# A change to a kernel

A Trainium2 kernel in raw Bass for eight cores. Each change is traced through the code before it is run; then its result is given, and at the end why.

## The inputs

From the reference program:

~~~python
kernel_name = 'mk_conv_preact_d2_conv_nchw512_e6a6fe'
~~~

The reference program's inputs, by name, type and shape, before any split over the cores:

~~~text
x: float32 [16, 512, 64, 64]
L0_conv_K_w: float32 [49, 512]
L0_conv_K_b: float32 [49]
L0_conv_conv0_w: float32 [512, 512]
L0_conv_conv0_b: float32 [512]
L0_conv_ln_w: float32 [512, 7, 7]
L0_conv_ln_b: float32 [512, 7, 7]
L0_conv_conv1_w: float32 [512, 512]
L0_conv_conv1_b: float32 [512]
L1_conv_WA: float32 [128, 512]
L1_conv_bA: float32 [128]
L1_conv_WB: float32 [128, 512]
L1_conv_bB: float32 [128]
L1_conv_WV: float32 [128, 512]
L1_conv_bV: float32 [128]
L1_conv_WR: float32 [512, 128]
L1_conv_bR: float32 [512]
~~~

## The kernel

This version passes the check below. Parts that the changes do not touch are left out, as marked.

~~~python
from contextlib import ExitStack
import concourse.bass as bass
from concourse import mybir
F32 = mybir.dt.float32
F16 = mybir.dt.float16
ALU = mybir.AluOpType
ACT = mybir.ActivationFunctionType
AX = mybir.AxisListType
P = 128
CORES = 8
BATCH_ALL, C, H, W = 16, 512, 64, 64
B = BATCH_ALL // CORES
HW = H * W
CT = C // P
K = 7
KK = K * K
SV, SH = 8, 4
PHASES = SV * SH
AV, AH = H // SV, W // SH
PIX = AV * AH
PHASED = PHASES * 2 * PIX
CHUNK = 512
CHUNKS = HW // CHUNK
GC = P // PHASES
PACK = CHUNK // PIX
PC = GC * PACK
PACKS = C // PC
PPT = P // PC
PAIR = 2
PAIRS = PACKS // PAIR
NT = HW // P
EB, FB = 2, 3
SROW = 12
ROWS = EB * SV
RROW = 2 * ROWS * SROW
# ... lines 36 to 43 left out
ADDS = SH
GROUP = C // 32
MID = C // 4
QKV = 3 * MID
EPS = 1e-5
K_SCALE = 256.0
W_SCALE = 32.0
F_SCALE = 8.0
X_RING, R_RING, T_RING, Y_RING, B_RING = 3, 3, 2, 2, 4
OUTS = CT * CHUNKS
O_RING, O_LEAD = 8, 5
XS_SIZE = 4096
LAST_OUT = 2
RAW_SLOTS = 6
NR = 4
LAG = 4
AHEAD = 3
ADD_AT, MEASURE_AT = 5, 6
POOL_ADDS = 2
MEAN_AT, VAR_AT = 2 * PPT - 1, 2 * PPT + 2
Y_HALF = PPT // 2
Y_FIRST, Y_SECOND = PPT - 2, PPT + 1
HIGHS_AT = {2 * PPT + 3 + m: (m,) for m in range(CHUNKS)} | {
# ... lines 67 to 78 stand in the diff
        return before + (t + 1 if i == 0 else 1)
    return before + (CT if i == 0 else 1) + t + 1
def tile_at(k, position):
    t, n = divmod(k - position, PPT)
    return t if n == 0 and t >= 0 else None
def qkv_bank(nt):
    return EARLY_BANK if nt == NR else nt % NR
# ... lines 86 to 91 left out
class Chain:
    def __init__(self, eng, sem):
        self.eng, self.sem, self.n = eng, sem, 0
    def after(self, ins):
        self.step(ins)
        self.eng.wait_ge(self.sem, self.n)
    def step(self, ins):
        self.n += 1
        ins.then_inc(self.sem, 1)
def conv_attention_program(nc, x, KwT, Kb, c0T, c0b, lnw, lnb, c1T, c1b, w1T, b1, WRT, bR, out):
    with ExitStack() as ctx:
        def sb(name, shape, dt):
            return ctx.enter_context(nc.sbuf_tensor(name, shape, dt))
        def sem(name):
            return ctx.enter_context(nc.semaphore(name))
        X = sb("X", [P, CT, HW], F32)
        N = sb("N", [P, CT * NROW], F16)
        YN = sb("YN", [P, HW], F32)
        CW = YN[:, :].bitcast(F16).rearrange("p (l h t o) -> p l h t o", l=2, h=2, t=CT)
        CWD = nc.dram_tensor("conv_weights", [P, 2 * HW], F16)
        V = YN[:, :]
        W1 = N[:, CT * PHASED:CT * PHASED + 2 * CT * QKV]
        W1h, W1l = (W1[:, k * CT * QKV:(k + 1) * CT * QKV].rearrange("p (t o) -> p t o", t=CT) for k in range(2))
        WR = N[:, CT * PHASED + 2 * CT * QKV:CT * PHASED + 2 * CT * QKV + 2 * C].bitcast(F32)
        assert CT * PHASED + 2 * CT * QKV + 2 * C <= CT * NROW
        S_AT, S_RING = PHASED, 2
        T1_AT = S_AT + S_RING * SREC
        assert T1_AT + PACK * TOEP <= (CT - 1) * PHASED
        W1f = N[:, (CT - 1) * PHASED:(CT - 1) * PHASED + 2 * CT * QKV].bitcast(F32).rearrange("p (t k) -> p t k", t=CT)
        XS = sb("XS", [P, XS_SIZE], F16)
        XT = XS[:, 0:NR * 2 * C].rearrange("p (r n) -> p r n", r=NR)
        GT = XS[:, 0:2 * C].bitcast(F32)
        GD = XS[:, 2 * C:2 * C + 2 * MID].bitcast(F32)
        RAW = sb("RAW", [P, (R_RING - 1) * PAIR * PACK * RROW], F16)
        ARENA = PACK * TOEP + PAIR * PACK * RROW
        TW = sb("TW", [P, ARENA], F16)
        YS = sb("YS", [P, Y_RING, CHUNK], F32)
        CWf = RAW[:, 0:2 * CT * C].bitcast(F32).rearrange("p (t o) -> p t o", t=CT)
        raw = RAW[:, :]
# ... lines 131 to 136 stand in the diff
        FRD = nc.dram_tensor("filters", [C, SREC], F16)
        ND = nc.dram_tensor("normalized", [C, NROW], F16)
        YD = nc.dram_tensor("convolved", [C, HW], F32)
        X1D = nc.dram_tensor("layer0", [C, HW], F32)
        layer0 = X1D.ap().rearrange("(t p) n -> p t n", p=P)
# ... lines 142 to 144 left out
        EX = arena[:, 2 * NT * KK:4 * NT * KK].rearrange("p (n h k) -> p n h k", h=2, k=KK)
        TB = arena[:, 0:NR * 2 * QKV].bitcast(F32).rearrange("p (r n) -> p r n", r=NR)
        AE = arena[:, NR * 2 * QKV:NR * 4 * QKV].bitcast(F32).rearrange("p (r n) -> p r n", r=NR)
        tail = max(4 * NT * KK, NR * 4 * QKV)
        assert tail + 4 * CHUNK <= ARENA and Y_RING == 2 and NR == 4
        XN = [YS[:, 0, :], YS[:, 1, :],
              arena[:, tail:tail + 2 * CHUNK].bitcast(F32), arena[:, tail + 2 * CHUNK:tail + 4 * CHUNK].bitcast(F32)]
        XN1 = [N[:, CT * PHASED - (r + 1) * 2 * CHUNK:CT * PHASED - r * 2 * CHUNK].bitcast(F32) for r in range(NR)]
        xs_used = X_RING * PACK * XROW
        assert xs_used + 2 * CT * KK <= XS_SIZE
        FH, FL = (XS[:, k:k + CT * KK].rearrange("p (t k) -> p t k", t=CT) for k in (xs_used, xs_used + CT * KK))
        KTh, KTl = sb("KTh", [P, CT, KK], F16), sb("KTl", [P, CT, KK], F16)
# ... lines 157 to 162 stand in the diff
        GM = sb("GM", [P, P], F32)
        ONE = sb("ONE", [P, P], F32)
        GSEL, QM, SCM = sb("GSEL", [P, P], F32), sb("QM", [P, P // GC], F32), sb("SCM", [P, C // GC], F32)
        F0, F1 = sb("F0", [P, CT, KK], F32), sb("F1", [P, CT, KK], F32)
        ST = sb("ST", [P, CT, 8, 6], F32)
        MV = sb("MV", [P, CT, 2], F32)
        NS = sb("NS", [P, 6, CT], F32)
        NRM = sb("NRM", [P, 2, CT], F32)
        MX4 = F1
        MX, MC, DG = sb("MX", [P, KK], F32), sb("MC", [P, 1], F32), sb("DG", [P, KK], F32)
        SE, RD = sb("SE", [P, KK], F32), sb("RD", [P, KK], F32)
        SCR = F0[:, :, :].rearrange("p t k -> p (t k)")[:, 0:C // GC]
        SC, RSC = sb("SC", [P, CT], F32), sb("RSC", [P, CT], F32)
        MC4 = RSC[:, :]
        NM, SS, RR = (sb(n, [P, NR, 2], F32) for n in ("NM", "SS", "RR"))
        bank = [ctx.enter_context(nc.psum_tensor(f"bank{k}", [P, 512], F32)) for k in range(8)]
        half = [b[:, :].bitcast(F16) for b in bank]
# ... lines 180 to 184 left out
        x1_in = [sem(f"x1_in{s}") for s in range(O_RING)]
        out_stored = [sem(f"out_stored{s}") for s in range(O_RING)]
# ... lines 187 to 195 left out
        xn_ready, hi_ready, lo_ready = sem("xn_ready"), sem("hi_ready"), sem("lo_ready")
# ... lines 197 to 212 left out
        raw_first, raw_in = sem("raw_first"), [sem(f"raw_in{k}") for k in range(R_RING)]
# ... lines 214 to 217 left out
        toep_ready = sem("toep_ready")
        pack_done = sem("pack_done")
        ys_ready = sem("ys_ready")
        y_out = [sem(f"y_out{k}") for k in range(Y_RING)]
        y_in = sem("y_in")
# ... lines 223 to 228 stand in the diff
        block = ctx.enter_context(nc.Block())
        def apart(eng):
            eng.sem_inc(turnstile, 1)
        def rows(t, k):
            return bass.AP(X, t * HW + (k + SV // 2) % SV * W, [[CT * HW, P], [SV * W, AV], [1, W]])
        def by_column(v):
            return v.rearrange("p (n v) -> p v n", v=SH)
        def plane(layer, t, q, lo):
            if layer == 0:
                return (t * PHASES + q) * XROW + lo * XPART + (AH if q < PHASES // 2 else 0)
            return t * PHASED + (q * 2 + lo) * PIX
        def phased(layer, t, k, lo):
            return bass.AP(N, plane(layer, t, k * SH, lo),
# ... lines 242 to 251 left out
        def pixels(layer, t, nt, lo):
            return bass.AP(N, plane(layer, t, nt, lo), [[CT * NROW, P], [1, PIX]])
# ... lines 254 to 267 left out
        def y_in_place(p0, p1, g):
            return bass.AP(YN, (p0 * PC + g) * HW, [[GC * HW, (p1 - p0) * PACK], [HW // SV, SV], [1, HW // SV]])
        def y_landed(i, t):
            return (i * (2 * CT + 1) + 2 * t + 2 + (t == CT - 1)) * GC * 16
        def y_stored(t, p0, p1, g):
            return bass.AP(YD, (t * P + p0 * PC) * HW + g * SH * PIX,
                           [[P * PIX, (p1 - p0) * PACK], [GC * SH * PIX, SV], [1, SH * PIX]])
        def uses(ring, k, of=PACKS):
# ... lines 276 to 278 left out
        def _(sp):
# ... lines 280 to 285 left out
            def fetch(i, k):
                t, j = divmod(k, CHUNKS)
                sp.wait_ge(out_stored[k % O_RING], (i * (OUTS // O_RING) + k // O_RING + 1) * 16)
                sp.dma_start(STG[k % O_RING], layer0[:, t, j * CHUNK:(j + 1) * CHUNK]
                             ).then_inc(x1_in[k % O_RING], 16)
            for r in range(O_RING):
                sp.sem_inc(out_stored[r], 16)
# ... lines 293 to 300 left out
            def image(i, more):
# ... lines 302 to 317 left out
                if i == 0:
# ... lines 319 to 322 left out
                    sp.dma_start(CWD.ap(), YN[:, :].bitcast(F16)).then_inc(cw_stored, 16)
                else:
                    sp.wait_ge(o_done, (i + 1) * OUTS)
                    sp.dma_start(YN[:, :].bitcast(F16), CWD.ap()).then_inc(cw_in, 16)
# ... lines 327 to 330 left out
                def fetch_x(k):
                    if k >= X_RING:
                        sp.wait_ge(pack_done, i * PACKS + k - X_RING + 1)
# ... lines 334 to 336 left out
                def fetch_filters(n):
                    if n >= R_RING:
                        sp.wait_ge(toep_ready, (i * PACKS + (n - R_RING + 1) * PAIR) * GC)
                    for g in range(GC):
                        for h in range(2):
                            if n == 0:
                                sp.dma_start(filters_in_slot(1, 1, g, h), filters_stored(1, 1, g)).then_inc(raw_in[0], 16)
                            else:
                                sp.dma_start(filters_in_slot(n * PAIR, PAIR, g, h), filters_stored(n * PAIR, PAIR, g)
                                             ).then_inc(raw_in[n % R_RING], 16)
# ... lines 347 to 353 left out
                store_filters(0, 0, PAIR * PC, fr_first_stored)
                store_filters(0, PAIR * PC, P, fr_stored[0])
                sp.wait_ge(raw_zeroed, (i + 1) * 2)
                apart(sp)
                sp.wait_ge(fr_first_stored, (i + 1) * 16)
                for g in range(GC // 2):
                    for h in range(2):
                        sp.dma_start(filters_in_slot(0, 1, g, h), filters_stored(0, 1, g)).then_inc(raw_first, 16)
                for k in range(PACKS):
                    if k in FR_STORE_AT:
                        store_filters(FR_STORE_AT.index(k) + 1, 0, P, fr_stored[FR_STORE_AT.index(k) + 1])
                    ahead = k + PAIR
                    if k == 0:
                        fetch_filters(0)
                        sp.wait_ge(fr_stored[0], (i + 1) * 16)
                        apart(sp)
                    if k % PAIR == 0 and ahead < PACKS:
                        if ahead % PPT == 0:
                            sp.wait_ge(fr_stored[ahead // PPT], (i + 1) * 16)
                            apart(sp)
                        fetch_filters(ahead // PAIR)
                    if k >= X_RING:
                        fetch_x(k)
                    if k == PPT + 7:
# ... lines 378 to 401 stand in the diff
                        dst = out[i, t * P:(t + 1) * P, j * CHUNK:(j + 1) * CHUNK]
                        sp.dma_start(dst, STG[k % O_RING]).then_inc(out_stored[k % O_RING], 16)
                        if O_RING <= k + O_LEAD < OUTS:
                            fetch(i, k + O_LEAD)
                else:
                    for k in range(0, OUTS, LAST_OUT):
                        t, j = divmod(k, CHUNKS)
                        sp.wait_ge(o_added, (i + 1) * OUTS + k + LAST_OUT)
                        at = slice(j * CHUNK, (j + LAST_OUT) * CHUNK)
# ... lines 411 to 414 left out
            for r in range(O_RING):
                sp.wait_ge(out_stored[r], ((B - 1) * (OUTS // O_RING) + 1) * 16)
            sp.wait_ge(last_stored, OUTS // LAST_OUT * 16)
        @block.gpsimd
        def _(pool):
            n = 0
            def put(ins):
                nonlocal n
                n += 1
                ins.then_inc(pool_const, 1)
                pool.wait_ge(pool_const, n)
            put(pool.memset(ID[:, :], 0.0))
            put(pool.affine_select(out=ID[:, :], in_=ID[:, :], compare_op=ALU.not_equal, fill=1.0, base=0,
                                   pattern=[[-1, P]], channel_multiplier=1))
            put(pool.tensor_copy(IDh[:, :], ID[:, :]))
            put(pool.memset(ONE[:, :], 1.0))
            for m, size, wide, value in ((GM, GROUP, GROUP, 1.0 / GROUP),):
                v = m[:, :].rearrange("p (a b) -> p a b", b=wide)
                put(pool.memset(m[:, :], value))
                put(pool.affine_select(out=v, in_=v, compare_op=ALU.is_ge, fill=0.0, base=0,
                                       pattern=[[-size, P // size], [0, wide]], channel_multiplier=1))
# ... lines 436 to 441 stand in the diff
                if ph == 0:
                    pool.wait_ge(norm_ready, scales(i, 1, t))
                    apart(pool)
                if m >= NR and m != (CT - 1) * CHUNKS:
                    pool.wait_ge(lo_ready, i * 32 + m - NR + 1)
                    apart(pool)
                pool.tensor_scalar(slot(m), piece(t, ph), NRM[:, 0, t:t + 1], NRM[:, 1, t:t + 1],
                                   ALU.mult, ALU.add).then_inc(xn_ready, 1)
            def normalize0(i, k):
                ph, t = tile_of(i, k)
                if k >= NR:
                    pool.wait_ge(lo0_ready[1], i * 16 + (k - NR) // 2 + 1)
                    apart(pool)
                pool.tensor_scalar(XN[k % NR].rearrange("p (a w) -> p a w", w=W), rows(t, ph), NRM[:, 0, t:t + 1],
                                   NRM[:, 1, t:t + 1], ALU.mult, ALU.add).then_inc(xn0_ready[1], 1)
            def low0(i, k):
                ph, t = tile_of(i, k)
                pool.wait_ge(hi0_ready, i * 32 + k + 1)
                pool.tensor_tensor(phased(0, t, ph, 1), by_column(XN[k % NR]), phased(0, t, ph, 0),
                                   ALU.subtract).then_inc(lo0_ready[1], 1)
            def low(i, m):
                t, ph = divmod(m, CHUNKS)
                pool.tensor_tensor(phased(1, t, ph, 1), by_tile(slot(m)), phased(1, t, ph, 0),
                                   ALU.subtract).then_inc(lo_ready, 1)
            def add_last_tile(i):
                add(i, CT - 1, range(SH - 1, SH))
            def add(i, t, cols):
                pool.wait_ge(y_in, y_landed(i, t))
                apart(pool)
                for c in cols:
                    xv, yv = residual(t, c)
                    pool.tensor_tensor(xv, xv, yv, ALU.add).then_inc(x1_added, 1)
            def scaled(i, nt):
# ... lines 475 to 477 left out
                pool.tensor_scalar(AE[:, s, 2 * MID:], AE[:, s, 2 * MID:], RR[:, s, 1:2], None, ALU.mult).then_inc(v_scaled, 1)
# ... lines 479 to 482 left out
            def split_image(i):
# ... lines 484 to 490 left out
                for a in range(0, whole, run):
                    pool.wait_ge(norm_ready, scales(i, 0, a // CHUNKS))
                    apart(pool)
                    if i:
                        pool.wait_ge(lo_ready, i * 32)
# ... lines 496 to 505 left out
            def image(i, more):
                pool.wait_ge(nd_stored, (2 * i + 1) * CT * 16)
                apart(pool)
                pool.wait_ge(t_done, (i + 1) * NT)
                pool.memset(N[:, S_AT:S_AT + S_RING * SREC].bitcast(F32), 0.0).then_inc(s_zeroed, 1)
                for r in range(RAW_SLOTS):
                    pool.wait_ge(out_stored[r], (i * (OUTS // O_RING) + 1) * 16)
                    apart(pool)
                if i == 0:
                    pool.wait_ge(cw_split, 2)
                    apart(pool)
                pool.memset(RAW[:, :].bitcast(F32), 0.0).then_inc(raw_zeroed, 1)
                pool.wait_ge(filters_done, (i + 1) * NT)
                apart(pool)
                pool.wait_ge(mx_in, i * 3 + 3)
                pool.memset(TW[:, 0:PACK * TOEP].bitcast(F32), 0.0).then_inc(t_zeroed, 1)
                pool.memset(TW[:, PACK * TOEP:ARENA].bitcast(F32), 0.0).then_inc(raw_zeroed, 1)
                pool.memset(N[:, T1_AT:T1_AT + PACK * TOEP].bitcast(F32), 0.0).then_inc(t_zeroed, 1)
# ... lines 524 to 526 left out
                apart(pool)
                normalize(i, 0)
                for m in range(SHARED):
                    normalize(i, m + 1)
                    pool.wait_ge(xn_ready, i * 32 + m + 1)
# ... lines 532 to 538 stand in the diff
                for m in range(before_add, (CT - 1) * CHUNKS + NR):
                    normalize(i, m)
                for nt in range(NT):
                    if nt < CHUNKS - NR:
                        normalize(i, (CT - 1) * CHUNKS + NR + nt)
# ... lines 544 to 548 left out
            def conv_weights(layer):
                h, l = (CW[:, layer, lo, :, :] for lo in range(2))
                pool.wait_ge(c_in, (layer + 1) * 16)
                pool.tensor_scalar(CWf, CWf, K_SCALE, None, ALU.mult).then_inc(cw_high, 1)
# ... lines 553 to 555 left out
                pool.tensor_tensor(l, CWf, h, ALU.subtract).then_inc(cw_split, 1)
# ... lines 557 to 563 left out
        def _(act):
            act.wait_ge(pool_const, POOL_CONST)
            roots = 0
            def root(t0, n):
                nonlocal roots
                roots += 1
                act.wait_ge(var_ready, roots)
                act.activation(NS[:, 3, t0:t0 + n], NS[:, 2, t0:t0 + n], ACT.Sqrt).then_inc(root_ready, 1)
            def normal(o, x, t):
                return act.activation(o, x, ACT.Identity, scale=NRM[:, 0, t:t + 1], bias=NRM[:, 1, t:t + 1])
            def high(i, m):
                t, ph = divmod(m, CHUNKS)
                if ph == 0:
                    act.wait_ge(norm_ready, scales(i, 1, t))
                    if t == CT - 1:
                        apart(act)
                        act.wait_ge(lo_ready, i * 32 + m)
                normal(phased(1, t, ph, 0), by_tile(piece(t, ph)), t).then_inc(hi_ready, 1)
# ... lines 582 to 586 left out
            def high0(i, k):
                ph, t = tile_of(i, k)
                act.wait_ge(xn0_ready[pool_normalizes(k)], normalized(i, k))
                act.activation(phased(0, t, ph, 0), by_column(XN[k % NR]), ACT.Copy).then_inc(hi0_ready, 1)
            def transposed(i, nt):
# ... lines 592 to 594 left out
                if nt == 2:
                    act.wait_ge(out_stored[6], (i * (OUTS // O_RING) + 1) * 16)
                act.activation(XT[:, nt % NR, :], half[T_BANK[nt % NR]], ACT.Copy).then_inc(t_read[0], 1)
            def split_image(i):
                whole = CT * CHUNKS
                run = CHUNKS if i == 0 else whole
                for a in range(0, whole, run):
# ... lines 602 to 605 left out
                    if a == 0:
# ... lines 607 to 609 left out
                        if i:
                            act.wait_ge(lo_ready, i * 32)
# ... lines 612 to 626 left out
            def image(i, more):
                transposed(i, 0)
                transposed(i, 2)
                for j in range(4):
# ... lines 631 to 634 left out
                    act.activation(EX[:, at, 0, :], LG[:, at, :], ACT.Copy).then_inc(eh_ready, 1)
# ... lines 636 to 639 left out
                act.activation(SCM[:, :], bank[5][:, 0:C // GC], ACT.Copy).then_inc(sc_ready, 1)
# ... lines 641 to 647 left out
                def fetch_y(t, p0, p1, groups):
                    for s in range(Y_RING):
                        stored = i * PACKS + t * PPT + p1
                        act.wait_ge(y_out[s], (stored + Y_RING - 1 - s) // Y_RING * 16)
                        apart(act)
                    for g in groups:
                        act.dma_start(y_in_place(p0, p1, g), y_stored(t, p0, p1, g)).then_inc(y_in, 16)
                for k in range(PACKS):
                    c, s = i * PACKS + k, k % Y_RING
                    act.wait_ge(pack_done, c + 1)
                    if c >= Y_RING:
                        act.wait_ge(y_out[s], (c // Y_RING) * 16)
                    for grp in range(PACK):
                        at, n = slice(grp * PIX, (grp + 1) * PIX), k * PACK + grp
                        act.activation(YS[:, s, at], bank[k % B_RING][:, at], ACT.Copy,
                                       scale=SCM[:, n:n + 1]).then_inc(ys_ready, 1)
                    act.wait_ge(ys_ready, (c + 1) * PACK)
                    act.dma_start(bass.AP(YD, k * PC * HW, [[PIX, P], [P * PIX, PACK], [1, PIX]]),
                                  YS[:, s, :].rearrange("p (g n) -> p g n", g=PACK)).then_inc(y_out[s], 16)
                    if tile_at(k, Y_FIRST) is not None:
                        if k < PPT and i == 0:
                            act.wait_ge(cw_stored, 16)
                            apart(act)
                        act.wait_ge(x1_added, (i * CT + tile_at(k, Y_FIRST) + 1) * ADDS)
# ... lines 672 to 679 stand in the diff
                        if m == CHUNKS:
                            for u in range(CT):
                                act.wait_ge(fr_stored[u], (i + 1) * 16)
                                apart(act)
# ... lines 684 to 694 stand in the diff
                    act.activation(AE[:, s, 0:MID], TB[:, s, 0:MID], ACT.Copy, scale=RR[:, s, 0:1]).then_inc(a_scaled, 1)
                def v_out(q):
                    act.wait_ge(v_done, i * NT + 4 * q + 4)
                    act.activation(YN[:, q * CHUNK:(q + 1) * CHUNK], bank[5 + q % 2][:, :], ACT.Copy).then_inc(v_read, 1)
                for nt in range(NT):
                    s = nt % NR
                    if nt < CHUNKS - AHEAD:
                        high(i, (CT - 1) * CHUNKS + AHEAD + nt)
# ... lines 703 to 705 left out
                    for m in range(2):
                        at = slice((m + 1) * MID, (m + 2) * MID)
                        act.activation(AE[:, s, at], TB[:, s, at], ACT.Exp, bias=NM[:, s, m:m + 1],
# ... lines 709 to 715 left out
                if more:
                    root(0, CT)
# ... lines 718 to 725 left out
        def _(v):
            ch = Chain(v, dve)
            v.sem_inc(x1_added, ADDS)
            v.sem_inc(o_added, OUTS)
            v.wait_ge(pool_const, POOL_CONST)
# ... lines 731 to 739 left out
            def mean_in(t0, n):
# ... lines 741 to 747 left out
                v.sem_inc(stats_in, 1)
            def spread_in(t0, n, avg):
# ... lines 750 to 756 left out
                v.sem_inc(stats_in, 1)
# ... lines 758 to 770 left out
            def scale_out(t0, n):
# ... lines 772 to 775 left out
                v.sem_inc(norm_ready, 1)
# ... lines 777 to 784 left out
            def low0(i, k):
                ph, t = tile_of(i, k)
                v.wait_ge(hi0_ready, i * 32 + k + 1)
                v.tensor_tensor(phased(0, t, ph, 1), by_column(XN[k % NR]), phased(0, t, ph, 0),
                                ALU.subtract).then_inc(lo0_ready[k % 2], 1)
            def low(i, m):
# ... lines 791 to 794 left out
                v.tensor_tensor(phased(1, t, ph, 1), by_tile(slot(m)), phased(1, t, ph, 0),
                                ALU.subtract).then_inc(lo_ready, 1)
            def logits(i, j):
                v.wait_ge(lg_done, i * 4 + j + 1)
                v.scalar_tensor_tensor(
                    out=LG[:, j * 8:(j + 1) * 8, :], in0=bank[LG_BANK[i > 0][j]][:, 0:8 * KK].rearrange("p (n k) -> p n k", k=KK),
                    scalar=1.0 / K_SCALE, in1=KB[:, :].unsqueeze(1).to_broadcast([P, 8, KK]),
                    op0=ALU.mult, op1=ALU.add).then_inc(lg_read, 1)
# ... lines 803 to 807 left out
            def transposed(i, nt):
# ... lines 809 to 811 left out
                if nt == 3:
                    v.wait_ge(out_stored[7], (i * (OUTS // O_RING) + 1) * 16)
# ... lines 814 to 831 left out
            def first_image():
# ... lines 833 to 836 left out
                v.sem_inc(kt_split, 1)
# ... lines 838 to 857 left out
            def image(i, more):
# ... lines 859 to 861 left out
                v.sem_inc(mx_in, 1)
# ... lines 863 to 866 left out
                v.sem_inc(mx_in, 1)
                v.wait_ge(mx_pe, i * 3 + 2)
                for j in range(5):
                    at = slice(j * 8, (j + 1) * 8)
                    if j < 4:
                        v.tensor_tensor(LG[:, at, :], LG[:, at, :], bank[5][:, 0:KK].unsqueeze(1).to_broadcast([P, 8, KK]),
                                        ALU.subtract).then_inc(lg_shifted, 1)
                    if j >= 1:
                        at = slice((j - 1) * 8, j * 8)
                        v.wait_ge(eh_ready, i * 4 + j)
                        v.tensor_tensor(EX[:, at, 1, :], LG[:, at, :], EX[:, at, 0, :], ALU.subtract).then_inc(el_ready, 1)
# ... lines 878 to 880 left out
                v.sem_inc(mx_in, 1)
# ... lines 882 to 889 left out
                v.tensor_tensor(FH[:, :, :], acc, RD[:, :].unsqueeze(1).to_broadcast([P, CT, KK]), ALU.mult).then_inc(f_in, 1)
                ch.after(v.tensor_tensor(F0[:, :, :], acc, RD[:, :].unsqueeze(1).to_broadcast([P, CT, KK]), ALU.mult))
                v.wait_ge(f_in, i * 4 + 1)
                v.tensor_tensor(FL[:, :, :], F0[:, :, :], FH[:, :, :], ALU.subtract).then_inc(f_in, 1)
# ... lines 894 to 900 left out
                v.sem_inc(stats_in, 1)
# ... lines 902 to 908 left out
                v.tensor_scalar(FH[:, :, :], F1[:, :, :], 0.0, F_SCALE, ALU.max, ALU.mult).then_inc(f_in, 1)
                ch.after(v.tensor_scalar(F0[:, :, :], F1[:, :, :], 0.0, F_SCALE, ALU.max, ALU.mult))
                v.wait_ge(f_in, i * 4 + 3)
                v.tensor_tensor(FL[:, :, :], F0[:, :, :], FH[:, :, :], ALU.subtract).then_inc(f_in, 1)
# ... lines 913 to 934 left out
                ch.after(v.tensor_tensor(SCR.rearrange("p (t n) -> p t n", t=CT),
                                         QM[:, :].unsqueeze(1).to_broadcast([P, CT, P // GC]),
                                         SC[:, :].unsqueeze(2).to_broadcast([P, CT, P // GC]), ALU.mult))
                v.sem_inc(sc_in, 1)
                spread_taps(1)
                def build(k):
                    n = k // PAIR
                    if k == 0:
                        v.wait_ge(raw_first, (i + 1) * 2 * GC * 16)
                    elif k == 1 or k % PAIR == 0:
                        per_image, used = uses(R_RING, n, PAIRS)
                        v.wait_ge(raw_in[n % R_RING], (i * per_image + used + 1) * 2 * GC * 16)
                    if k < T_RING:
                        v.wait_ge(t_zeroed, i * 2 + k + 1)
                    else:
                        v.wait_ge(pack_done, i * PACKS + k - T_RING + 1)
                    home, rp, r_at = raw_slot(k)
                    into, tp, t_at = toeplitz(k)
                    for g in range(GC):
                        v.tensor_copy(
                            bass.AP(into, g * PHASES * tp + t_at + g * SH,
                                    [[tp, PHASES], [TOEP, PACK], [ROWS * GC * SH, 2 * FB], [GC * SH, ROWS], [1, SH]]),
                            bass.AP(home, g * PHASES * rp + r_at,
                                    [[rp, PHASES], [RROW, PACK], [SH, 2 * FB], [2 * SROW, ROWS], [1, SH]])
                        ).then_inc(toep_ready, 1)
                def add(t, cols):
                    for c in cols:
                        xv, yv = residual(t, c)
# ... lines 963 to 968 stand in the diff
                        measure(t, k)
                for k in range(PACKS):
                    build(k)
                    t, n = divmod(k, PPT)
                    if k in SPREAD_TAPS_AT:
                        spread_taps(SPREAD_TAPS_AT[k])
                    if t:
# ... lines 976 to 982 left out
                        if n == PPT - 1 and t == CT - 1:
                            measure_x1(t - 1, range(CHUNKS))
                    if tile_at(k, MEAN_AT) is not None:
                        mean_in(tile_at(k, MEAN_AT), 1)
                    if tile_at(k, VAR_AT - 1) is not None:
                        spread_in(tile_at(k, VAR_AT - 1), 1, 1.0)
                    if tile_at(k, VAR_AT) is not None:
                        variance(tile_at(k, VAR_AT), 1, 1.0)
                    if tile_at(k, VAR_AT + 1) is not None:
                        scale_out(tile_at(k, VAR_AT + 1), 1)
                    if k == 2 * PPT + 2:
                        v.wait_ge(w1_in, (i + 1) * 32)
                        ch.step(v.tensor_scalar(W1h, W1f, W_SCALE, None, ALU.mult))
                    if k == 2 * PPT + 3:
# ... lines 997 to 1002 stand in the diff
                    low(i, m)
                variance(CT - 2, 1, 1.0)
                for m in range(SHARED + LOWS_MEANWHILE, SHARED + 2 * LOWS_MEANWHILE):
                    low(i, m)
                scale_out(CT - 2, 1)
                for m in range(SHARED + 2 * LOWS_MEANWHILE, (CT - 2) * CHUNKS + LOWS_EARLY):
# ... lines 1009 to 1012 left out
                def lows_meanwhile(step):
                    a = (CT - 2) * CHUNKS + LOWS_EARLY + step * LOWS_MEANWHILE
                    for m in range(a, min(a + LOWS_MEANWHILE, (CT - 1) * CHUNKS)):
                        low(i, m)
                norm(CT - 1, 1, lows_meanwhile)
                for m in range((CT - 1) * CHUNKS, (CT - 1) * CHUNKS + AHEAD):
# ... lines 1019 to 1021 left out
                    v.wait_ge(exp_done, (i * NT + nt + 1) * 2)
                    v.reciprocal(RR[:, s, :], SS[:, s, :]).then_inc(rr_ready, 1)
                measures = [(t, k) for t in range(CT) for k in range(CHUNKS)] if more else []
                for nt in range(NT):
                    s = nt % NR
# ... lines 1027 to 1033 stand in the diff
                                    negate=True).then_inc(nm_ready, 1)
                    if nt < CHUNKS - AHEAD:
                        low(i, (CT - 1) * CHUNKS + AHEAD + nt)
                    if nt >= 1:
                        sums(nt - 1)
# ... lines 1039 to 1041 left out
                    if more and nt == X_MEAN_AT:
                        assert not measures
# ... lines 1044 to 1050 left out
                ch.after(v.tensor_copy(GD, bank[4][:, 0:MID]))
                v.sem_inc(gt_in, 1)
# ... lines 1053 to 1055 left out
                ch.after(v.tensor_copy(GT, bank[7][:, :]))
                v.sem_inc(gt_in, 1)
                def add_out(k):
                    r = k % O_RING
                    v.wait_ge(x1_in[r], (i * (OUTS // O_RING) + k // O_RING + 1) * 16)
# ... lines 1061 to 1080 left out
        def _(pe):
            pe.wait_ge(pool_const, POOL_CONST)
            pe.sem_inc(o_done, OUTS)
            averages = 0
            def average_mean(m, t0, n):
                nonlocal averages
                averages += 1
                pe.wait_ge(stats_in, 2 * averages - 1)
                pe.matmul(bank[7][:, CT + t0:CT + t0 + n], m[:, :], MV[:, t0:t0 + n, 1], start=True, stop=False,
                          skip_group_check=True)
                pe.matmul(bank[7][:, t0:t0 + n], m[:, :], MV[:, t0:t0 + n, 0], start=False, stop=True,
                          skip_group_check=True).then_inc(stats_pe, 1)
            def average_spread(m, t0, n):
                pe.wait_ge(stats_in, 2 * averages)
                pe.matmul(bank[7][:, CT + t0:CT + t0 + n], m[:, :], NS[:, 1, t0:t0 + n], start=False, stop=True,
                          skip_group_check=True).then_inc(stats_pe, 1)
            def average(m, t0, n):
                average_mean(m, t0, n)
                average_spread(m, t0, n)
            def logits_tile(t):
# ... lines 1101 to 1103 left out
                for nt in range(NT):
                    j, k = divmod(nt, 8)
                    o = bank[LG_BANK[0][j]][:, k * KK:(k + 1) * KK]
                    for lo, wt in ((0, KTh), (0, KTl), (1, KTh)):
                        first = t == 0 and k == 0 and lo == 0 and wt is KTh
                        mm = pe.matmul(o, pixels(0, t, nt, lo), wt[:, t, :], start=first,
                                       stop=(t == CT - 1 and lo == 1), skip_group_check=True)
                    if t == CT - 1 and k == 7:
                        mm.then_inc(lg_done, 1)
            def logits_image(i, product):
                for nt in range(NT):
# ... lines 1115 to 1123 left out
                    for t in range(CT):
                        for lo, wt in ((0, KTh), (0, KTl), (1, KTh)):
                            mm = pe.matmul(o, pixels(0, t, nt, lo), wt[:, t, :],
                                           start=(t == 0 and lo == 0 and wt is KTh), stop=(t == CT - 1 and lo == 1))
                    if k == 7:
                        mm.then_inc(lg_done, 1)
            def image(i, more):
                pe.wait_ge(o_added, (i + 1) * OUTS)
                def turn(nt):
                    if nt < NR and T_BANK[nt] in LG_BANK[i > 0]:
                        last = max(j for j in range(4) if LG_BANK[i > 0][j] == T_BANK[nt])
                        pe.wait_ge(lg_read, i * 4 + last + 1)
                    if nt >= NR:
                        pe.wait_ge(t_read[nt % 2], i * (NT // 2) + nt // 2 - 1)
                    for t in range(CT):
                        for lo in range(2):
                            a = (t * 2 + lo) * P
                            mm = pe.transpose(half[T_BANK[nt % NR]][:, a:a + P], pixels(0, t, nt, lo), IDh[:, :])
                    mm.then_inc(t_done, 1)
# ... lines 1143 to 1146 left out
                pe.transpose(bank[5][0:KK, 0:P], MX[:, :], ID[:, :]).then_inc(mx_pe, 1)
                pe.wait_ge(mx_in, i * 3 + 2)
                pe.matmul(bank[5][:, 0:KK], ONE[0:KK, :], DG[0:KK, :], start=True, stop=True).then_inc(mx_pe, 1)
                for nt in range(NT):
# ... lines 1151 to 1153 left out
                    for t in range(CT):
                        for lo, e in ((0, 0), (0, 1), (1, 0)):
                            a = (t * 2 + lo) * P
                            mm = pe.matmul(bank[4][:, t * KK:(t + 1) * KK], XT[:, nt % NR, a:a + P], EX[:, nt, e, :],
                                           start=(nt == 0 and t == 0 and lo == 0 and e == 0), stop=(nt == NT - 1 and lo == 1),
                                           skip_group_check=True)
                    mm.then_inc(filters_done, 1)
                    if nt == SUM_AT:
                        pe.wait_ge(mx_in, i * 3 + 3)
                        pe.matmul(bank[5][:, 0:KK], ONE[:, :], SE[:, :], start=True, stop=True).then_inc(mx_pe, 1)
                    if nt + NR - 1 < NT:
                        turn(nt + NR - 1)
                for layer in range(2):
# ... lines 1167 to 1179 left out
                    for o in range(CT):
                        for t in range(CT):
                            mm = pe.matmul(bank[6][:, o * KK:(o + 1) * KK], CW[:, layer, 0, t, o * P:(o + 1) * P], FL[:, t, :],
                                           start=False, stop=(t == CT - 1), skip_group_check=True)
                    mm.then_inc(f_pe, 1)
# ... lines 1185 to 1187 left out
                pe.matmul(bank[5][:, 0:C // GC], GSEL[:, :], SCR, start=True, stop=True).then_inc(sc_pe, 1)
                for k in range(PACKS):
# ... lines 1190 to 1192 left out
                    if c >= B_RING:
                        pe.wait_ge(ys_ready, (c - B_RING + 1) * PACK)
                    pe.wait_ge(toep_ready, (c + 1) * GC)
                    home, tp, t_at = toeplitz(k)
                    for grp in range(PACK):
                        blocks = [(e, f) for f in (1, 0, 2) for e in range(EB)]
                        for n, (e, f) in enumerate(blocks):
                            b0, nb = max(0, 1 - f), AH - abs(f - 1)
                            o = bass.AP(bank[k % B_RING], grp * PIX + b0, [[CHUNK, P], [AH, AV], [1, nb]])
                            for wl, xl in ((0, 0), (0, 1), (1, 0)):
                                at = t_at + grp * TOEP + ((wl * FB + FB - 1 - f) * EB + EB - 1 - e) * P
                                lhs = bass.AP(home, at, [[tp, P], [1, P]])
                                at = (k % X_RING * PACK + grp) * XROW + e * AH + xl * XPART + b0 + f - 1
                                rhs = bass.AP(XS, at, [[XS_SIZE, P], [AH, AV], [1, nb]])
                                mm = pe.matmul(o, lhs, rhs, start=(n == 0 and wl == 0 and xl == 0),
                                               stop=(n == len(blocks) - 1 and wl == 1))
                    mm.then_inc(pack_done, 1)
                    if k < PACKS - 1 and tile_at(k, MEAN_AT) is not None:
                        average_mean(GM, tile_at(k, MEAN_AT), 1)
                    if tile_at(k, MEAN_AT + 1) is not None:
                        average_spread(GM, tile_at(k, MEAN_AT + 1), 1)
                average(GM, CT - 2, 1)
                def attend(nt):
                    s, q = nt % NR, nt // 4
                    pe.wait_ge(a_scaled, i * NT + nt + 1)
                    pe.wait_ge(v_scaled, i * NT + nt + 1)
                    pe.matmul(bank[4][:, 0:MID], AE[:, s, 0:MID], AE[:, s, MID:2 * MID], start=(nt == 0),
                              stop=(nt == NT - 1)).then_inc(gd_done, 1)
                    if nt % 4 == 0 and q >= 2:
# ... lines 1222 to 1250 stand in the diff
                    if more and nt == X_MEAN_AT + 3:
                        average_spread(GM, 0, CT)
                    if nt >= LAG:
                        attend(nt - LAG)
                for nt in range(NT - LAG, NT):
                    attend(nt)
                pe.wait_ge(gt_in, i * 2 + 1)
                pe.matmul(bank[7][:, :], GD, WR, start=True, stop=True).then_inc(gt_pe, 1)
                pe.wait_ge(gt_in, i * 2 + 2)
                pe.wait_ge(v_read, i * 8 + 8)
                def product(k):
# ... lines 1262 to 1266 left out
                    pe.matmul(bank[O_BANK[k % 4]][:, :], GT[:, t * P:(t + 1) * P], V[:, j * CHUNK:(j + 1) * CHUNK],
# ... lines 1268 to 1275 left out
            for t in range(CT):
                average(GM, t, 1)
                if t == 0:
                    pe.wait_ge(kt_split, 1)
                else:
                    logits_tile(t - 1)
            logits_tile(CT - 1)
# ... lines 1283 to 1289 stand in the diff
LG_BANK = ((0, 1, 2, 3), (0, 1, 0, 1))
def kernel(**inputs):
    import numpy as np
    import concourse.bacc as bacc
    from concourse.bass_utils import run_bass_kernel_spmd
# ... lines 1295 to 1303 left out
    weights = {
# ... lines 1305 to 1313 left out
        "b1": np.concatenate([a(L1 + "bA"), a(L1 + "bB"), a(L1 + "bV")]).reshape(1, QKV),
# ... lines 1315 to 1325 left out
~~~

## The check

Each version is built for the chip and then run in the instruction-level simulator with its race detector on. The run must end, and the outputs must be finite and agree with the reference within bounds. A version can fail by a data race, a semaphore race, a deadlock, NaN or inf, wrong values, a read of memory that it has not written, or a refusal by the build. The simulator fills memory that was never written with NaN and refuses most reads of bytes that still belong to an earlier tile.

## Change 1, to the kernel above

~~~diff
--- before.py
+++ after.py
@@ -67,12 +67,16 @@
     3 * PPT + 4 + m: (CHUNKS + 2 * m, CHUNKS + 2 * m + 1) for m in range(CHUNKS // 2)}
 FR_STORE_AT = (1, 6, 12)
 SPREAD_TAPS_AT = {4: 2, 10: 3}
-SHARED, LOWS_MEANWHILE, LOWS_EARLY = CHUNKS + 2, 2, 3
+SHARED, LOWS_MEANWHILE, LOWS_EARLY = CHUNKS + 2, 2, 2
 assert LOWS_EARLY + 3 * LOWS_MEANWHILE >= CHUNKS and SHARED + 2 * LOWS_MEANWHILE <= (CT - 2) * CHUNKS
 X_MEAN_AT = 28
 SUM_AT = 16
 DVE_ODD_PIECE = (0, CT * CHUNKS - 1)
 PREFILL = NR + 1
+PARTIAL = 12
+MEAN_PART, SPREAD_PART = 5, 7
+P_BANK = (4, 5)
+PIECES = 3
 def scales(i, layer, t):
     before = 0 if i == 0 else 2 * CT + (i - 1) * (CT + 1)
     if layer == 0:
@@ -131,6 +135,10 @@
         assert RAW_SLOTS * CHUNK * 2 <= (R_RING - 1) * PAIR * PACK * RROW
         STG = [raw[:, k * 2 * CHUNK:(k + 1) * 2 * CHUNK].bitcast(F32) for k in range(RAW_SLOTS)] + [
             XS[:, k * 2 * CHUNK:(k + 1) * 2 * CHUNK].bitcast(F32) for k in (2, 3)]
+        IN_RAW = (R_RING - 1) * PAIR * PACK * RROW // (2 * QKV)
+        assert (PARTIAL - IN_RAW) * 2 * QKV <= XS_SIZE
+        PART = [raw[:, k * 2 * QKV:(k + 1) * 2 * QKV].bitcast(F32) for k in range(IN_RAW)] + [
+            XS[:, k * 2 * QKV:(k + 1) * 2 * QKV].bitcast(F32) for k in range(PARTIAL - IN_RAW)]
         FROW = K * SROW
         FRW = CT * 2 * FROW + SH
         FR = sb("FR", [P, FRW], F16)
@@ -157,6 +165,7 @@
         LW, LB = sb("LW", [P, CT, KK], F32), sb("LB", [P, CT, KK], F32)
         KB = sb("KB", [P, KK], F32)
         B1 = sb("B1", [P, QKV], F32)
+        B1P, SEL = sb("B1P", [P, QKV], F16), sb("SEL", [P, P], F16)
         C0B, C1B, RB = sb("C0B", [P, CT], F32), sb("C1B", [P, CT], F32), sb("RB", [P, CT], F32)
         ID = sb("ID", [P, P], F32)
         IDh = sb("IDh", [P, P], F16)
@@ -223,6 +232,7 @@
         x1_added = sem("x1_added")
         ab_done, tb_ready, nm_ready, exp_done = (sem(n) for n in ("ab_done", "tb_ready", "nm_ready", "exp_done"))
         a_scaled, v_scaled = sem("a_scaled"), sem("v_scaled")
+        b1_split, part_done, part_read = sem("b1_split"), sem("part_done"), sem("part_read")
         gd_done, v_done, v_read = sem("gd_done"), sem("v_done"), sem("v_read")
         gt_in, gt_pe = sem("gt_in"), sem("gt_pe")
         o_done, o_added = sem("o_done"), sem("o_added")
@@ -378,24 +388,34 @@
                         sp.dma_start(W1f, w1T).then_inc(w1_in, 16)
                         sp.dma_start(WR, WRT).then_inc(w1_in, 16)
                 for s in range(Y_RING):
+                    sp.wait_ge(y_out[s], ((i + 1) * PACKS - Y_RING) // Y_RING * 16)
+                    apart(sp)
+                for g in range(GC):
+                    sp.dma_start(y_in_place(Y_HALF, PPT - 2, g), y_stored(CT - 1, Y_HALF, PPT - 2, g)).then_inc(y_in, 16)
+                for s in range(Y_RING):
                     sp.wait_ge(y_out[s], (i + 1) * PACKS // Y_RING * 16)
                     apart(sp)
                 for g in range(GC // 2, GC):
                     sp.dma_start(y_in_place(PPT - 2, PPT, g), y_stored(CT - 1, PPT - 2, PPT, g)).then_inc(y_in, 16)
                 if more:
-                    sp.wait_ge(x1_added, ((i + 1) * CT + 1) * ADDS)
+                    sp.wait_ge(y_in, y_landed(i, CT - 1))
+                    apart(sp)
                     for t in range(CT):
+                        sp.wait_ge(x1_added, (i * CT + t + 2) * ADDS)
+                        apart(sp)
                         sp.dma_start(layer0[:, t, :], X[:, t, :]).then_inc(x1_stored, 16)
                     sp.wait_ge(x1_stored, (i + 1) * CT * 16)
                     apart(sp)
-                    for k in range(O_RING):
-                        fetch(i, k)
                     sp.wait_ge(xn_ready, (i + 1) * 32)
                     apart(sp)
                     sp.wait_ge(hi_ready, (i + 1) * 32)
                     for t in range(CT):
                         for h in range(2):
                             load(i + 1, t, h)
+                    sp.wait_ge(tb_ready, i * NT + PREFILL + PARTIAL)
+                    apart(sp)
+                    for k in range(O_RING):
+                        fetch(i, k)
                     for k in range(OUTS):
                         t, j = divmod(k, CHUNKS)
                         sp.wait_ge(o_added, (i + 1) * OUTS + k + 1)
@@ -436,6 +456,10 @@
                 put(pool.affine_select(out=v, in_=v, compare_op=ALU.is_ge, fill=0.0, base=size - 1,
                                        pattern=[[size, P // size], [0, wide]], channel_multiplier=-1))
             put(pool.memset(FR[:, :], 0.0))
+            put(pool.memset(B1P[:, :], 0.0))
+            put(pool.memset(SEL[:, :], 0.0))
+            for k in range(PIECES):
+                put(pool.memset(SEL[32 * k:32 * k + 1, :], 1.0))
             assert n == POOL_CONST
             def normalize(i, m):
                 t, ph = divmod(m, CHUNKS)
@@ -532,7 +556,7 @@
                     apart(pool)
                     pool.wait_ge(hi_ready, i * 32 + m + 1)
                     low(i, m)
-                before_add = (CT - 2) * CHUNKS + LOWS_EARLY + NR
+                before_add = (CT - 2) * CHUNKS + NR
                 for m in range(SHARED + 1, before_add):
                     normalize(i, m)
                 add_last_tile(i)
@@ -672,8 +696,6 @@
                         fetch_y(tile_at(k, Y_FIRST), 0, Y_HALF, range(GC))
                     if tile_at(k, Y_SECOND) is not None:
                         fetch_y(tile_at(k, Y_SECOND), Y_HALF, PPT, range(GC))
-                    if k == PACKS - 1:
-                        fetch_y(CT - 1, Y_HALF, PPT - 2, range(GC))
                     if tile_at(k, VAR_AT - 1) is not None:
                         root(tile_at(k, VAR_AT - 1), 1)
                     for m in HIGHS_AT.get(k, ()):
@@ -684,11 +706,18 @@
                         high(i, m)
                 root(CT - 2, 1)
                 fetch_y(CT - 1, PPT - 2, PPT, range(GC // 2))
-                for m in range(2 * CHUNKS, (CT - 1) * CHUNKS):
+                for m in range(2 * CHUNKS, 2 * CHUNKS + 2):
                     high(i, m)
-                root(CT - 1, 1)
-                for m in range((CT - 1) * CHUNKS, (CT - 1) * CHUNKS + AHEAD):
-                    high(i, m)
+                for j in range(PARTIAL):
+                    act.wait_ge(part_done, i * PARTIAL + j + 1)
+                    act.activation(PART[j], bank[P_BANK[j % 2]][:, 0:QKV], ACT.Copy, scale=1.0 / W_SCALE
+                                   ).then_inc(part_read, 1)
+                    if j < CHUNKS - 2:
+                        high(i, 2 * CHUNKS + 2 + j)
+                    if j == SPREAD_PART:
+                        root(CT - 1, 1)
+                    if j >= PARTIAL - AHEAD:
+                        high(i, (CT - 1) * CHUNKS + j - PARTIAL + AHEAD)
                 def a_scale(nt):
                     s = nt % NR
                     act.wait_ge(rr_ready, i * NT + nt + 1)
@@ -963,6 +992,15 @@
                         v.tensor_tensor(xv, xv, yv, ALU.add).then_inc(x1_added, 1)
                 def y_whole(t):
                     v.wait_ge(y_in, y_landed(i, t))
+                def split_bias():
+                    left, h = W1f[:, 0, :], W1f[:, 1, :].bitcast(F16)[:, 0:QKV]
+                    ch.after(v.tensor_scalar(left, B1[:, :], W_SCALE, None, ALU.mult))
+                    for p in range(PIECES):
+                        row = slice(32 * p, 32 * p + 1)
+                        ch.after(v.tensor_copy(h, left))
+                        ch.step(v.tensor_copy(B1P[row, :], h[row, :]))
+                        ch.after(v.tensor_tensor(left, left, h, ALU.subtract))
+                    v.sem_inc(b1_split, 1)
                 def measure_x1(t, ks):
                     v.wait_ge(x1_added, (i * CT + t + 2) * ADDS)
                     for k in ks:
@@ -997,6 +1035,8 @@
                         v.wait_ge(dve, ch.n)
                         ch.after(v.scalar_tensor_tensor(out=W1l, in0=W1f, scalar=W_SCALE, in1=W1h, op0=ALU.mult, op1=ALU.subtract))
                         v.sem_inc(w1_split, 1)
+                    if i == 0 and k == 2 * PPT + 4:
+                        split_bias()
                 v.wait_ge(lo_ready, i * 32 + SHARED)
                 spread_in(CT - 2, 1, 1.0)
                 for m in range(SHARED, SHARED + LOWS_MEANWHILE):
@@ -1027,7 +1067,11 @@
                     v.wait_ge(ab_done, i * NT + nt + 1)
                     if nt >= NR:
                         v.wait_ge(a_scaled, i * NT + nt - NR + 1)
-                    v.scalar_tensor_tensor(out=TB[:, s, :], in0=bank[qkv_bank(nt)][:, 0:QKV], scalar=1.0 / W_SCALE, in1=B1[:, :],
+                    rest = B1[:, :]
+                    if PREFILL <= nt < PREFILL + PARTIAL:
+                        v.wait_ge(part_read, i * PARTIAL + nt - PREFILL + 1)
+                        rest = PART[nt - PREFILL]
+                    v.scalar_tensor_tensor(out=TB[:, s, :], in0=bank[qkv_bank(nt)][:, 0:QKV], scalar=1.0 / W_SCALE, in1=rest,
                                            op0=ALU.mult, op1=ALU.add).then_inc(tb_ready, 1)
                     v.wait_ge(tb_ready, i * NT + nt + 1)
                     v.tensor_reduce(NM[:, s, :], TB[:, s, MID:].rearrange("p (m k) -> p m k", m=2), AX.X, ALU.max,
@@ -1222,29 +1266,51 @@
                         pe.wait_ge(v_read, i * 8 + q - 1)
                     pe.transpose(bank[5 + q % 2][:, (nt % 4) * P:(nt % 4 + 1) * P], AE[:, s, 2 * MID:],
                                  ID[:, :]).then_inc(v_done, 1)
-                def mix(nt, tiles):
+                def mix(o, nt, tiles, fresh, last):
                     for t in tiles:
                         for lo, wt in ((0, W1h), (0, W1l), (1, W1h)):
-                            mm = pe.matmul(bank[qkv_bank(nt)][:, 0:QKV], pixels(1, t, nt, lo), wt[:, t, :],
-                                           start=(t == 0 and lo == 0 and wt is W1h), stop=(t == CT - 1 and lo == 1))
+                            mm = pe.matmul(o, pixels(1, t, nt, lo), wt[:, t, :],
+                                           start=(fresh and t == tiles[0] and lo == 0 and wt is W1h),
+                                           stop=(last and t == tiles[-1] and lo == 1))
                     return mm
+                def qkv(nt):
+                    return bank[qkv_bank(nt)][:, 0:QKV]
+                def partial(j):
+                    nt, o = PREFILL + j, bank[P_BANK[j % 2]][:, 0:QKV]
+                    pe.wait_ge(lo_ready, i * 32 + (CT - 3) * CHUNKS + nt // 4 + 1)
+                    if j >= 2:
+                        pe.wait_ge(part_read, i * PARTIAL + j - 1)
+                    pe.matmul(o, SEL[:, :], B1P[:, :], start=True, stop=False)
+                    mix(o, nt, range(CT - 2), False, True).then_inc(part_done, 1)
                 pe.wait_ge(w1_split, i + 1)
                 pe.wait_ge(w1_in, (i + 1) * 32)
                 pe.wait_ge(ys_ready, (i + 1) * PACKS * PACK)
                 early_phases = (PREFILL - 1) // SH + 1
                 pe.wait_ge(lo_ready, i * 32 + (CT - 3) * CHUNKS + early_phases)
                 for nt in range(PREFILL):
-                    mix(nt, range(CT - 2))
-                average(GM, CT - 1, 1)
-                pe.wait_ge(lo_ready, i * 32 + (CT - 2) * CHUNKS + early_phases)
-                for nt in range(PREFILL):
-                    mix(nt, range(CT - 2, CT - 1))
+                    mix(qkv(nt), nt, range(CT - 2), True, False)
+                pe.wait_ge(b1_split, 1)
+                for j in range(PARTIAL):
+                    partial(j)
+                    if j == MEAN_PART:
+                        pe.wait_ge(lo_ready, i * 32 + (CT - 2) * CHUNKS + early_phases)
+                        for nt in range(PREFILL):
+                            mix(qkv(nt), nt, range(CT - 2, CT - 1), False, False)
+                        average_mean(GM, CT - 1, 1)
+                    if j == SPREAD_PART:
+                        average_spread(GM, CT - 1, 1)
+                pe.wait_ge(part_read, (i + 1) * PARTIAL)
                 for nt in range(NT):
                     if nt >= PREFILL:
                         pe.wait_ge(tb_ready, i * NT + nt - NR + 1)
                     if nt % 4 == 0:
                         pe.wait_ge(lo_ready, i * 32 + (CT - 1) * CHUNKS + nt // 4 + 1)
-                    mm = mix(nt, range(CT) if nt >= PREFILL else range(CT - 1, CT))
+                    if nt < PREFILL:
+                        mm = mix(qkv(nt), nt, range(CT - 1, CT), False, True)
+                    elif nt < PREFILL + PARTIAL:
+                        mm = mix(qkv(nt), nt, range(CT - 2, CT), True, True)
+                    else:
+                        mm = mix(qkv(nt), nt, range(CT), True, True)
                     mm.then_inc(ab_done, 1)
                     if more and nt == X_MEAN_AT + 2:
                         average_mean(GM, 0, CT)
@@ -1283,7 +1349,7 @@
             for i in range(B - 1):
                 image(i, True)
             image(B - 1, False)
-POOL_CONST = 4 + 3 + 1
+POOL_CONST = 4 + 3 + 1 + 2 + PIECES
 O_BANK = (2, 3, 5, 6)
 T_BANK = (2, 3, 0, 1)
 EARLY_BANK = 6
~~~

### Trace

1. Hunks, in order.
 - Constants: `LOWS_EARLY` 3 to 2; new `PARTIAL`, `MEAN_PART`, `SPREAD_PART`, `P_BANK`, `PIECES`.
 - `PART`: twelve f32 [P,384] views over RAW and XS.
 - New SBUF `B1P`, `SEL`; new semaphores `b1_split`, `part_done`, `part_read`.
 - SP: takes over the YN fetch of rows `Y_HALF..PPT-2` of tile 3; X1D stores wait per tile; `fetch` into STG moves behind `tb_ready`.
 - Pool: constants for `B1P`/`SEL`; `before_add` 23 to 20.
 - Act: drops `fetch_y(CT - 1, Y_HALF, PPT - 2, ...)`; adds the partial evacuation loop.
 - DVE: `split_bias`; TB adds `PART` for 12 tiles.
 - PE: `mix` generalised; `partial` on banks 4 and 5.
 - `POOL_CONST` updated.

2. Sizes. SV=8, SH=4, PHASES=32, PIX=128, GC=4, PC=16, PACKS=32, PPT=8, CT=4. ROWS=16 and RROW=384, so RAW holds 6144 halves and IN_RAW = 6144//768 = 8. The other four PARTs take 3072 of XS's 4096 halves, and the assert holds. `LOWS_EARLY + 3 * LOWS_MEANWHILE` = 8 >= CHUNKS.

3. SBUF growth is 768+256 = 1024 bytes. A full total needs NROW and TOEP, whose definitions are left out, so none is claimed.

4. Pool constants: 4 + 3 + 1 + 2 + 3 = 13 puts against `POOL_CONST` = 13, each waited in turn. SEL's rows 0, 32, 64 start quadrants. DVE and PE both wait `pool_const`. Closed.

5. `split_bias` at k=20, i=0. Does it destroy W1f too soon? W1h (k=18) and W1l (k=19, `ch.after`) have finished with W1f. Tile 3's layer-1 planes overwrite this region only after `norm_ready`, which DVE increments later. In each piece, `ch.after` on the subtraction also counts the preceding `ch.step`, so the next write of `h` follows the row copy. The DVE wait for B1's load is in a left-out line; nothing is assumed of it.

6. Partials. PE writes bank 4 or 5 with `start=True` from SEL x B1P, giving 32*b, then accumulates tiles 0 and 1. Act scales by 1/32 into PART, and DVE adds bank/32 for tiles 2 and 3. The arithmetic agrees. For j=0,1 the banks' earlier readers precede `ys_ready` or the previous image's output; for j=2, `part_read` >= i*12+1; for j=11, >= i*12+10. Before `attend` reuses 4 and 5, `part_read` >= (i+1)*12. Prefill groups sit in banks 0-3 and 6 and statistics in 7, so no `first_mm` clears another group's bank.

7. PART overlays. RAW's reads by `build` and XS's reads by PE precede `part_done`, because PE waits for all packs. STG slots are fetched only at `tb_ready` >= i*32+17, when nt=0..16 have read all twelve PARTs. GT and GD are written by DVE after its TB loop. Closed by that wait.

8. Lows, pool and deadlock. Pool normalises to m=19 before the add; m=19 needs `lo_ready` 16, and lows 16 and 17 need only `xn_ready` 18. PE partials need lows 0..15; after j=5, `lo_ready` 16+2 = 18 is exactly what DVE reaches before `lows_meanwhile`. Act's `high` at j=0..5 covers m=18..23. `root(CT-1)` at j=7 needs `average_mean`, which PE issues after j=5, and `average_spread`, which PE issues after j=7. No cycle shows in the printed lines.

9. The moved YN fetch. `y_in_place(4, 6, g)` writes YN partitions 64..95 with tile 3. Each tile's convolution reuses YN, so tile 2's adds must have read it first. In the old code Act issued this at k=31, after its own k=30 line `act.wait_ge(x1_added, (i * CT + tile_at(k, Y_FIRST) + 1) * ADDS)`; for tile 3 and i=0 that is 4*ADDS, and with DVE's initial `v.sem_inc(x1_added, ADDS)` it means tiles 0, 1, 2 added.

10. Question: does SP inherit that wait? SP now waits only `y_out[s]` >= `((i + 1) * PACKS - Y_RING) // Y_RING * 16` = 15*16 for i=0. That covers packs 0,2,..,28 and 1,3,..,29. Act issues pack 29's store at k=29, before its `x1_added` wait at k=30, so these counts say nothing about tile 2's adds. SP's earlier waits do not help: `fetch_x(31)` needs `pack_done` 29, and the last `fetch_filters` needs the builds of packs 0..25.

11. Could DVE order imply it? Pack 29 depends on `build(29)`. In the loop `build(k)` runs first and the adds under `if t:` follow. `ADD_AT` is 5, which for t=3 is k=29. The exact add lines are left out, but `ADD_AT` = 5 beside an Act wait at n=6 puts tile 2's add after `build(29)`. Nothing then orders that add's read of YN[64:96] before SP's write. By contrast, the following SP fetch waits 16*16, including pack 31, whose store Act issues after the k=30 wait; that one is protected.

12. The moved fetch also touches `y_in`: DVE's `y_whole(2)` wants 6*64 = 384, and the new SP increments raise the same semaphore, behind the `y_out[s]` waits of step 10. The Trainium skill's DMA page says nothing orders DMAs across the 16 engines and that the completion semaphore is the ordering available, so being issued later is by itself no cover.

13. Remaining SP lines: the X1D stores wait `(i*CT+t+2)*ADDS`, and loads of the next image follow `x1_stored`, `xn_ready` and `hi_ready`. These close.

14. Weighing: bias, partial banks and overlays hold. The relocated fetch lost the `x1_added` wait that guarded YN. An unordered DMA write against tile 2's add should be met first as a data race. The remaining doubt is the unseen position of the add.

Verdict before the run: it fails with a data race (chance of passing: 23 in 100).

### Result

The version failed with a data race.

~~~text
RaceCondition: Single-core race (core 0)
WRITE(YN) without proper synchronization with prior op READ(YN) which is DVE instruction #348, but this WRITE is only synchronized with DVE instructions through #347. The current op is SDMA packets on HWDGE queue of SP (qSPDynamicHW) engines 0,1,2,3,4,5,6,7 (#194 on engine 0).
Prior Instruction I-3766 : DVE TensorTensor wait:S[y_in]>=384 out=[dt.float32@X_set+8192:[[16384, 128], [64, 8], [512, 8], [4, 16]]] in=[dt.float32@X_set+8192:[[16384, 128], [64, 8], [512, 8], [4, 16]], dt.float32@YN_set:[[4096, 128], [512, 8], [1, 128]]] op=AluOpType.add  update:S[x1_added]++1
Current Instruction I-339 :  SP DMACopy out=[dt.float32@YN_set+262144:[[16384, 8], [512, 8], [1, 512]]] in=[dt.float32@convolved_set+1835008:[[2048, 64], [1, 1], [1, 512]]] queue=qSPDynamicHW mode=Copy oob_is_err=True cce_op=AluOpType.bypass single_packet=False ant_dge_precooked=False  update:S[y_in]+=16
~~~

## Trying a fix

Steps 9 to 11 found it: SP copy I-339 writes YN[64:96] without a wait that covers DVE add I-3766, tile 2's, which reads it; SP is ordered only through DVE #347. SP must wait `x1_added` >= `(i + 1) * CT * ADDS`, as Act did.

~~~diff
--- before.py
+++ after.py
@@ -391,4 +391,5 @@
                     sp.wait_ge(y_out[s], ((i + 1) * PACKS - Y_RING) // Y_RING * 16)
                     apart(sp)
+                sp.wait_ge(x1_added, (i + 1) * CT * ADDS)
                 for g in range(GC):
                     sp.dma_start(y_in_place(Y_HALF, PPT - 2, g), y_stored(CT - 1, Y_HALF, PPT - 2, g)).then_inc(y_in, 16)
~~~

With the initial ADDS, the new threshold counts the adds of tiles 0 to 2 of image i, so every reader of the old YN rows precedes SP's write, and DVE's `y_in` >= 384 wait precedes the new increments. Those adds need only Act's fetches, so no cycle appears. Tile 3's adds need SP's own increments and cannot disturb the count. The remaining risk is a second fault in the PART overlays or partial banks that this race hid. Chance of passing: 82 in 100.

The patched version passed the check.

The run confirms that the fault is gone and that no cycle forms; the patched version was not run on a chip. The wait cures the fault and gives up only the overlap of this fetch with tile 2's adds, which Act's wait also excluded. The forecast's "need only Act's fetches" is too narrow: DVE issues those adds behind builds that need SP's filter fetches, issued earlier. Returning the fetch to Act would also mend it.

## Why change 1 failed

The rule that decides the case comes from the code and the message: YN may be refilled only after its readers finish. Waiting for the source's writers, through `y_out[s]`, does not supply that unless a store it counts was issued behind a wait for those readers. Before the change the order of Act's own queue protected these lines.

A chip can be harmed: the Trainium skill's DMA page makes a wait on the issuing sequencer the only hold on a DMA, so tile-3 data could replace unread tile-2 data.

The trace in hindsight. The verdict before the run was right, for the right cause; step 10 decided it by its count of `y_out`. One step is false. Step 8: "PE partials need lows 0..15"; the last partial has nt = 16 and waits for 8 + 16 // 4 + 1 = 13, so lows 0 to 12. The same step's "lows 16 and 17 need only `xn_ready` 18" leaves out a need: `low` subtracts `phased(1, t, ph, 0)`, which Act's `high` writes, so highs 16 and 17 must be done too; Act issues both before its partial loop, so no cycle follows.

Step 11 guessed the add's place from `ADD_AT`, its lines being left out; the message's order of the DVE instructions agrees with it. Step 8's account of the lows also touches left-out lines.

In the patched version the `x1_added` wait puts SP's new `y_in` increments after tile 2's adds.

To carry over. When a DMA is moved from one engine's queue to another, list every wait that stood ahead of it on the old queue, and check that on the new queue the DMA is still ordered, by its own wait or through another, after the last reader of the destination as well as after the writer of the source.
